# A change to a kernel

A Trainium2 kernel in Tile for eight cores. Each change is traced through the code before it is run; then its result is given, and at the end why.

## The inputs

From the reference program:

~~~python
kernel_name = 'mk_seq_postln_d1_jaxref_r4_c45933'
_drawn_inputs = setup_float32
def setup_float32(seed: int=0):
    np.random.seed(seed)
    _w = jnp.asarray
    def _L0_attn_setup():
        import jax, jax.numpy as jnp
        import numpy as np
        K_FACTOR = 0.5
        key = jax.random.key(0)
        k1, k2, k3, k4 = jax.random.split(key, 4)
        B, S, H, I = (1, 512, 1024, 2752)
        x = jax.random.normal(k1, (B, S, H), dtype=jnp.float32)
        w_gate = jax.random.normal(k2, (I, H), dtype=jnp.float32) * 0.02
        w_up = jax.random.normal(k3, (I, H), dtype=jnp.float32) * 0.02
        w_down = jax.random.normal(k4, (H, I), dtype=jnp.float32) * 0.02
        return {'x': x, 'w_gate': w_gate, 'w_up': w_up, 'w_down': w_down}
    _L0_attn_in = _L0_attn_setup()
    def _L0_ffn_setup():
        import jax, jax.numpy as jnp
        import numpy as np
        LORA_SCALING = 1.0 / 2.0
        def _qlora_linear(x, wq, A, B):
            w = jnp.tile(wq, (1, 4))
            base = x @ w.T
            lora = x @ A.T @ B.T
            return base + lora * LORA_SCALING
        key = jax.random.key(0)
        ks = jax.random.split(key, 10)
        d, h, r = (1024, 2752, 2)
        return {'x': jax.random.normal(ks[0], (16, 1, d), dtype=jnp.float32), 'w1q': jax.random.normal(ks[1], (h, d // 4), dtype=jnp.float32) * 0.02, 'a1': jax.random.normal(ks[2], (r, d), dtype=jnp.float32) * 0.02, 'b1': jax.random.normal(ks[3], (h, r), dtype=jnp.float32) * 0.02, 'w3q': jax.random.normal(ks[4], (h, d // 4), dtype=jnp.float32) * 0.02, 'a3': jax.random.normal(ks[5], (r, d), dtype=jnp.float32) * 0.02, 'b3': jax.random.normal(ks[6], (h, r), dtype=jnp.float32) * 0.02, 'w2q': jax.random.normal(ks[7], (d, h // 4), dtype=jnp.float32) * 0.02, 'a2': jax.random.normal(ks[8], (r, h), dtype=jnp.float32) * 0.02, 'b2': jax.random.normal(ks[9], (d, r), dtype=jnp.float32) * 0.02}
    _L0_ffn_in = _L0_ffn_setup()
    _d = {'L0_attn_x': _L0_attn_in['x'], 'L0_attn_w_gate': _L0_attn_in['w_gate'], 'L0_attn_w_up': _L0_attn_in['w_up'], 'L0_attn_w_down': _L0_attn_in['w_down'], 'L0_ffn_w1q': _L0_ffn_in['w1q'], 'L0_ffn_a1': _L0_ffn_in['a1'], 'L0_ffn_b1': _L0_ffn_in['b1'], 'L0_ffn_w3q': _L0_ffn_in['w3q'], 'L0_ffn_a3': _L0_ffn_in['a3'], 'L0_ffn_b3': _L0_ffn_in['b3'], 'L0_ffn_w2q': _L0_ffn_in['w2q'], 'L0_ffn_a2': _L0_ffn_in['a2'], 'L0_ffn_b2': _L0_ffn_in['b2']}
    _x0 = _d['L0_attn_x']
    _d['L0_attn_x'] = jax.random.normal(jax.random.fold_in(jax.random.key(0), 1), (2, 1024, 1024), dtype=_x0.dtype)
    del _x0
    return _d
def setup_float32(seed=0):
    import zlib
    import numpy as np
    out = dict(_drawn_inputs(seed))
    spreads = {}
    factors = {'L0_ffn_a1': 8.0,
     'L0_ffn_b1': 8.0,
     'L0_ffn_a3': 8.0,
     'L0_ffn_b3': 8.0,
     'L0_ffn_a2': 8.0,
     'L0_ffn_b2': 8.0}
    for name, (base, spread) in spreads.items():
        noise = np.random.default_rng([zlib.crc32(name.encode()), seed]).standard_normal(out[name].shape)
        drawn = base * np.exp(spread * noise) if base else spread * noise
        out[name] = jnp.asarray(drawn.astype(out[name].dtype))
    for name, factor in factors.items():
        out[name] = (out[name] * factor).astype(out[name].dtype)
    return out
def setup_inputs():
    return {k: jnp.asarray(v).astype(jnp.bfloat16) for k, v in setup_float32(0).items()}
~~~

## The kernel

This version passes the check below.

~~~python
import concourse.bass as bass
import concourse.tile as tile
from concourse import mybir
from concourse.libnrt import PhysicalAddress, get_dma_mask_from_physical, logical_to_physical_core_id
from concourse.masks import make_identity
BF = mybir.dt.bfloat16
F32 = mybir.dt.float32
ALU = mybir.AluOpType
ACTF = mybir.ActivationFunctionType
AX = mybir.AxisListType
ENG = mybir.EngineType
H = 1024
I = 2752
KEEP = I - int(0.5 * I)
NK = H // 128
GROUPS = [list(range(8))]
C1 = [min(c * 128, I - 128) for c in range(22)]
Q = I // 4
REM = Q - 5 * 128
RATIO, KAPPA = 0.774, 0.000543
DAMP = [1.0, 0.7, 0.5]
NCNT = 4
SUB = 2048
ZV = 1664
SENDERS = [[(1, 2, 4), (3, 5), (6, 7)], [(1,), (2, 4), (3, 5), (6,), (7,)]]
NWARM = 12
def slices(widths):
    o, res = 0, []
    for w in widths:
        res.append((o, w))
        o += w
    return res
GL = slices([128, 384, 512, 512, 512, 704])
GS = slices([128, 384, 512, 512, 512, 512, 192])
US = slices([768, 896, 1088])
WDS = [(0, 8), (8, 6), (14, 4), (18, 4)]
def input_shard_spec():
    return {"L0_attn_x": ("core_a", ("core_b", "hbm"), None)}
def kernel(tc, ins, outs):
    nc = tc.nc
    V, S, G, PE = nc.vector, nc.scalar, nc.gpsimd, nc.tensor
    x = ins["L0_attn_x"][0]
    wg, wu, wd = ins["L0_attn_w_gate"], ins["L0_attn_w_up"], ins["L0_attn_w_down"]
    w1, w3, w2 = ins["L0_ffn_w1q"], ins["L0_ffn_w3q"], ins["L0_ffn_w2q"]
    out = outs[0].rearrange("b s h -> (b s) h")
    pid = nc.sync.partition_id()
    RB = I * 12 + 128
    UPO = 2 * RB
    with (
        tc.sbuf_pool(name="const", bufs=1) as cp,
        tc.sbuf_pool(name="wA", bufs=1) as wA,
        tc.sbuf_pool(name="act", bufs=1) as ap,
        tc.sbuf_pool(name="lp", bufs=1) as lp,
        tc.sbuf_pool(name="small", bufs=1) as sp,
        tc.sbuf_pool(name="sgp", bufs=2) as sgp,
        tc.tile_pool(name="pmm", bufs=6, space=bass.MemoryType.PSUM) as pmm,
        tc.tile_pool(name="ptr", bufs=2, space=bass.MemoryType.PSUM) as ptr,
        tc.manual_schedule(engines={ENG.PE, ENG.SP, ENG.DVE, ENG.Activation}),
    ):
        xT = cp.tile([128, NK, 256], BF, name="xT")
        nc.sync.dma_start_transpose(xT[:], x[:, :])
        wgT, wuT = [], []
        for n, (i0, w) in enumerate(GL):
            t = wA.tile([128, NK, w], BF, name=f"wg{n}", offset=i0 * 16)
            nc.sync.dma_start_transpose(t[:], wg[i0 : i0 + w, :])
            wgT.append(t)
        for n, (i0, w) in enumerate(US):
            t = wA.tile([128, NK, w], BF, name=f"wu{n}", offset=I * 16 + i0 * 16)
            nc.sync.dma_start_transpose(t[:], wu[i0 : i0 + w, :])
            wuT.append(t)
        warm = cp.tile([128, 512], BF, name="warm")
        V.memset(warm[:], 0.0)
        psw = pmm.tile([128, 512], F32, name="mm")
        for _ in range(NWARM):
            PE.matmul(psw[:], warm[:, :128], warm[:], start=True, stop=True)
        ident = cp.tile([128, 128], BF, name="ident")
        make_identity(nc, ident[:])
        mhalf = cp.tile([128, 1], F32, name="mhalf")
        G.memset(mhalf[:], -0.5)
        iotan = cp.tile([128, 8], F32, name="iotan")
        G.iota(iotan[:], pattern=[[1, 8]], base=0, channel_multiplier=0, allow_small_or_imprecise_dtypes=True)
        G.tensor_scalar(iotan[:], iotan[:], -1.0, -0.5, ALU.mult, ALU.add)
        a2z = ap.tile([32, I], BF, name="a2z", offset=UPO)
        a13n = ap.tile([128, H], BF, name="a13n", offset=UPO + 5504)
        b2z = ap.tile([128, 8, 128], BF, name="b2z", offset=UPO + 5504 + 2048)
        bzs = [lp.tile([86, 8, 128], BF, name=f"bz{n}", offset=7552 + 2048 * n) for n in range(4)]
        bn = sp.tile([86, 2, 64], BF, name="bn")
        b2n = sp.tile([128, 8, 2], BF, name="b2n")
        V.memset(a13n[:], 0.0)
        for q in range(4):
            S.dma_start(a13n[32 * q : 32 * q + 2, :], ins["L0_ffn_a1" if q < 2 else "L0_ffn_a3"][:, :])
        V.memset(a2z[:], 0.0)
        S.dma_start(b2n[:], ins["L0_ffn_b2"].rearrange("(p j) r -> p j r", p=128))
        S.dma_start(a2z[0:2, :], ins["L0_ffn_a2"][:, :])
        for j in range(2):
            S.dma_start(bn[:, j, :], ins[("L0_ffn_b1", "L0_ffn_b3")[j]].rearrange("(p j) r -> p (j r)", p=86))
        V.memset(b2z[:], 0.0)
        for n in range(4):
            V.memset(bzs[n][:], 0.0)
        a2r = sp.tile([32, 4 * REM], BF, name="a2r")
        V.tensor_copy(a2r[:].rearrange("r (c i) -> r c i", c=4), a2z[:].rearrange("r (c i) -> r c i", c=4)[:, :, 640:Q])
        for q in range(4):
            V.tensor_copy(b2z[:, :, 32 * q : 32 * q + 2], b2n[:])
        for n in range(4):
            for q in range(4):
                V.tensor_copy(bzs[n][:, :, 32 * q : 32 * q + 2], bn[:, q // 2, n * 16 : n * 16 + 16].rearrange("p (j r) -> p j r", r=2))
        aT = cp.tile([128, NK, 128], BF, name="aT")
        a2T = cp.tile([128, 6, 4, 32], BF, name="a2T")
        bT = lp.tile([128, I], BF, name="bT", offset=0)
        b2T = lp.tile([128, H], BF, name="b2T", offset=5504)
        def small_factors(part):
            pt = ptr.tile([128, 8, 128], BF, name="tr")
            if part == 0:
                for k in range(NK):
                    PE.transpose(pt[:, k, :], a13n[:, k * 128 : k * 128 + 128], ident[:])
                S.activation(aT[:], pt[:], ACTF.Copy)
            elif part == 1:
                for j in range(8):
                    PE.transpose(pt[:, j, :], b2z[:, j, :], ident[:])
                S.activation(b2T[:].rearrange("r (p j) -> r j p", j=8), pt[:], ACTF.Copy)
            elif part == 2:
                for m in range(5):
                    for c in range(4):
                        PE.transpose(pt[:, m, c * 32 : c * 32 + 32], a2z[:, c * Q + m * 128 : c * Q + m * 128 + 128], ident[:32, :32])
                for p in range(2):
                    PE.transpose(pt[: 2 * REM, 5, p * 32 : p * 32 + 32], a2r[:, 2 * REM * p : 2 * REM * p + 2 * REM], ident[:32, :32])
                S.activation(a2T[:, 0:5].rearrange("p m c r -> p m (c r)"), pt[:, 0:5, :], ACTF.Copy)
                S.activation(a2T[: 2 * REM, 5, 0:2].rearrange("p c r -> p (c r)"), pt[: 2 * REM, 5, 0:64], ACTF.Copy)
            else:
                n = part - 3
                for j in range(8):
                    PE.transpose(pt[:, j, :86], bzs[n][:, j, :], ident[:86, :86])
                S.activation(bT[:].rearrange("r (p j) -> r j p", j=32)[:, n * 8 : n * 8 + 8, :], pt[:, :, :86], ACTF.Copy)
        s32 = [ap.tile([128, I], F32, name=f"s32_{r}", offset=r * RB) for r in range(2)]
        ab = [ap.tile([128, I], F32, name=f"ab_{r}", offset=r * RB + I * 4) for r in range(2)]
        junk = [ap.tile([128, I], BF, name=f"junk_{r}", offset=r * RB + I * 8) for r in range(2)]
        asum = [sp.tile([128, len(GS)], F32, name=f"asum_{r}") for r in range(2)]
        T = [sp.tile([128, NCNT + 1], F32, name=f"T_{r}") for r in range(2)]
        C = [sp.tile([128, NCNT + 1], F32, name=f"C_{r}") for r in range(2)]
        Cp = sp.tile([128, 4], F32, name="Cp")
        Sa = sp.tile([128, 2], F32, name="Sa")
        km = [sp.tile([128, 4], F32, name=f"km_{r}") for r in range(2)]
        kk = sp.tile([128, 4], F32, name="kk")
        tm = sp.tile([128, 4], F32, name="tm")
        mean = [sp.tile([128, 1], F32, name=f"mean_{r}") for r in range(2)]
        def count(r, lo, hi, t, c):
            if r == 0:
                V.tensor_scalar(junk[0][:, lo:hi], ab[0][:, lo:hi], t, None, ALU.is_ge, ALU.add, accum_out=c)
            else:
                S.activation(junk[1][:, lo:hi], ab[1][:, lo:hi], ACTF.Sign, bias=t, accum_out=c)
        def newton(r, i):
            if r == 0:
                V.scalar_tensor_tensor(T[0][:, i + 1 : i + 2], C[0][:, i : i + 1], km[0][:, i : i + 1], tm[:, i : i + 1], ALU.mult, ALU.add)
                if i + 1 < NCNT:
                    G.tensor_add(tm[:, i + 1 : i + 2], T[0][:, i + 1 : i + 2], kk[:, i + 1 : i + 2])
            else:
                d = sp.tile([128, 1], F32, name=f"d{i}")
                G.tensor_mul(d[:], C[1][:, i : i + 1], km[1][:, i : i + 1])
                G.tensor_add(T[1][:, i + 1 : i + 2], T[1][:, i : i + 1], d[:])
        def half_count(t, s, c):
            S.activation(junk[0][:, SUB // 2 : SUB], ab[0][:, SUB // 2 : SUB], ACTF.Sign, scale=-1.0, bias=t, accum_out=s)
            count(0, 0, SUB // 2, t, c)
        def gate(n, r):
            i0, w = GS[n]
            m = max(m for m, (o, _) in enumerate(GL) if o <= i0)
            o = i0 - GL[m][0]
            ps = pmm.tile([128, 512], F32, name="mm")
            for k in range(NK):
                PE.matmul(ps[:, :w], xT[:, k, r * 128 : r * 128 + 128], wgT[m][:, k, o : o + w], start=k == 0, stop=k == NK - 1)
            S.activation(s32[r][:, i0 : i0 + w], ps[:, :w], ACTF.Silu)
        def absolute(n, r):
            i0, w = GS[n]
            V.scalar_tensor_tensor(ab[r][:, i0 : i0 + w], s32[r][:, i0 : i0 + w], -1.0, s32[r][:, i0 : i0 + w], ALU.mult, ALU.max, accum_out=asum[r][:, n : n + 1])
        SCALE = [KAPPA / SUB * (I / SUB)] + [KAPPA / SUB * d for d in DAMP]
        SMALL = {0: (0, 1), 1: (2,)}
        for n in range(5):
            for r in range(2):
                gate(n, r)
                absolute(n, r)
            for part in SMALL.get(n, ()):
                small_factors(part)
        for r in range(2):
            V.reduce_sum(mean[r][:], asum[r][:, 0:5], axis=AX.X)
            (V if r == 0 else G).tensor_scalar(T[r][:, 0:1], mean[r][:], (RATIO if r == 0 else -RATIO) / SUB, None, ALU.mult)
            for i in range(4):
                G.tensor_scalar(km[r][:, i : i + 1], mean[r][:], SCALE[i] * (1.0 if r == 0 else -0.5), None, ALU.mult)
        G.tensor_scalar(kk[:, 0:1], km[0][:, 0:1], -SUB / 4.0, None, ALU.mult)
        G.tensor_scalar(kk[:, 1:4], km[0][:, 1:4], -float(KEEP), None, ALU.mult)
        G.tensor_add(tm[:, 0:1], T[0][:, 0:1], kk[:, 0:1])
        half_count(T[0][:, 0:1], Sa[:, 0:1], Cp[:, 0:1])
        V.scalar_tensor_tensor(C[0][:, 0:1], Sa[:, 0:1], -0.5, Cp[:, 0:1], ALU.mult, ALU.add)
        newton(0, 0)
        half_count(T[0][:, 1:2], Sa[:, 1:2], Cp[:, 0:1])
        V.tensor_scalar(Cp[:, 3:4], Sa[:, 1:2], -0.5, SUB / 4.0, ALU.mult, ALU.add)
        for n in (5, 6):
            i0, w = GS[n]
            gate(n, 0)
            absolute(n, 0)
            count(0, i0, i0 + w, T[0][:, 1:2], Cp[:, n - 4 : n - 3])
            gate(n, 1)
            S.activation(ab[1][:, i0 : i0 + w], s32[1][:, i0 : i0 + w], ACTF.Abs)
        V.reduce_sum(C[0][:, 1:2], Cp[:], axis=AX.X)
        count(1, 0, SUB, T[1][:, 0:1], C[1][:, 0:1])
        newton(1, 0)
        upT = ap.tile([128, 22, 256], BF, name="upT", offset=UPO)
        def up(c2):
            ps = pmm.tile([128, 512], F32, name="mm")
            for j in range(2):
                i0 = C1[2 * c2 + j]
                n = max(n for n, (o, w) in enumerate(US) if o <= i0)
                o = i0 - US[n][0]
                for k in range(NK):
                    PE.matmul(ps[:, j * 256 : j * 256 + 256], wuT[n][:, k, o : o + 128], xT[:, k, :], start=k == 0, stop=k == NK - 1)
            S.activation(upT[:, 2 * c2 : 2 * c2 + 2, :], ps[:].rearrange("p (j r) -> p j r", j=2), ACTF.Copy)
        names = ("f2", "sg", "be", "u", "spc", "vs", "thr")
        fs = [{nm: sp.tile([128, 1], F32, name=f"{nm}{r}") for nm in names} for r in range(2)]
        z = [ap.tile([128, I], F32, name=f"z{r}", offset=r * RB + I * 8) for r in range(2)]
        sm = [None, None]
        tt = [None, None]
        def finish_a(r):
            m = fs[r]
            if r == 0:
                t, c = T[0][:, NCNT : NCNT + 1], C[0][:, NCNT : NCNT + 1]
                E = V
            else:
                t = sp.tile([128, 1], F32, name="t1")
                c = sp.tile([128, 1], F32, name="c1")
                E = G
                G.tensor_scalar(t[:], T[1][:, NCNT : NCNT + 1], -1.0, None, ALU.mult)
                G.tensor_scalar(c[:], C[1][:, NCNT : NCNT + 1], 0.5, I / 2 + 0.25, ALU.mult, ALU.add)
                G.tensor_scalar(c[:], c[:], 8388608.0, -8388608.0, ALU.add, ALU.add)
                t, c = t[:], c[:]
            tt[r] = t
            E.tensor_scalar(m["f2"][:], c, float(KEEP), -2.0, ALU.is_gt, ALU.mult)
            E.tensor_scalar(m["sg"][:], m["f2"][:], 1.0, None, ALU.add)
            E.tensor_scalar(m["be"][:], m["f2"][:], t, -1.0, ALU.mult, ALU.mult)
            if r == 0:
                V.tensor_scalar(z[r][:, :ZV], ab[r][:, :ZV], m["sg"][:], m["be"][:], ALU.mult, ALU.add)
                S.activation(z[r][:, ZV:], ab[r][:, ZV:], ACTF.Identity, scale=m["sg"][:], bias=m["be"][:])
            else:
                S.activation(z[r][:], ab[r][:], ACTF.Identity, scale=m["sg"][:], bias=m["be"][:])
            G.tensor_scalar(m["u"][:], c, 0.5 - KEEP, m["sg"][:], ALU.add, ALU.mult)
            G.tensor_scalar(m["spc"][:], m["u"][:], 0.5, t, ALU.is_equal, ALU.mult)
        def finish_b(r):
            m, t = fs[r], tt[r]
            v8 = sp.tile([128, 8], F32, name=f"v8{r}")
            o8 = sp.tile([128, 8], F32, name=f"o8{r}")
            V.scalar_tensor_tensor(z[r][:], z[r][:], t, z[r][:], ALU.is_lt, ALU.mult)
            V.max(v8[:], z[r][:])
            V.scalar_tensor_tensor(o8[:], iotan[:], m["u"][:], v8[:], ALU.is_equal, ALU.mult, accum_out=m["vs"][:])
            V.tensor_scalar(m["vs"][:], m["vs"][:], m["sg"][:], m["be"][:], ALU.mult, ALU.add)
            V.tensor_add(m["thr"][:], m["vs"][:], m["spc"][:])
            sm[r] = ap.tile([128, I], BF, name=f"sm_{r}", offset=r * RB + I * 8)
        def mask(r, g):
            cs = slice(g * 1024, min(g * 1024 + 1024, I))
            V.scalar_tensor_tensor(sm[r][:, cs], ab[r][:, cs], fs[r]["thr"][:], s32[r][:, cs], ALU.is_ge, ALU.mult)
        c2 = 0
        for i in range(1, NCNT + 1):
            up(c2)
            up(c2 + 1)
            c2 += 2
            if i < NCNT:
                newton(0, i)
                count(0, 0, I, T[0][:, i + 1 : i + 2], C[0][:, i + 1 : i + 2])
            if i > 1:
                newton(1, i - 1)
            count(1, 0, I, T[1][:, i : i + 1], C[1][:, i : i + 1])
            if i == NCNT - 1:
                finish_a(0)
                finish_b(0)
        finish_a(1)
        while c2 < 11:
            up(c2)
            c2 += 1
        hT = [ap.tile([128, 22, 128], BF, name=f"hT_{r}", offset=r * RB + I * 10) for r in range(2)]
        def masked_h(r, g):
            rs_ = slice(r * 128, r * 128 + 128)
            c0 = g * 8
            nch = min(8, 22 - c0)
            pt = ptr.tile([128, 8, 128], BF, name="tr")
            for j in range(nch):
                PE.transpose(pt[:, j, :], sm[r][:, C1[c0 + j] : C1[c0 + j] + 128], ident[:])
            if g < 2:
                mask(r, g + 1)
            V.tensor_mul(hT[r][:, c0 : c0 + nch, :], pt[:, :nch, :], upT[:, c0 : c0 + nch, rs_])
        wdT = []
        for n, (c0, nch) in enumerate(WDS):
            t = wA.tile([128, nch, H], BF, name=f"wd{n}", offset=c0 * H * 2)
            full = min(nch, 21 - c0)
            nc.sync.dma_start_transpose(t[:, 0:full, :], wd[:, c0 * 128 : c0 * 128 + full * 128])
            if full < nch:
                nc.sync.dma_start_transpose(t[:, full : full + 1, :], wd[:, I - 128 : I])
                G.memset(t[0:64, full, :], 0.0)
            wdT.append(t)
        off = 22 * H * 2
        w13T, w13r = [], []
        for j, w in enumerate((w1, w3)):
            t = wA.tile([128, 2, I], BF, name=f"w13_{j}", offset=off)
            off += 2 * I * 2
            nc.sync.dma_start_transpose(t[:], w[:, :])
            w13T.append(t)
            t = wA.tile([128, 2, 4 * REM], BF, name=f"w13r_{j}", offset=off)
            off += 2 * 4 * REM * 2
            for k in range(2):
                G.tensor_copy(t[:, k].rearrange("p (c i) -> p c i", c=4), w13T[j][:, k].rearrange("p (c i) -> p c i", c=4)[:, :, 640:Q])
            w13r.append(t)
        w2T = wA.tile([128, 6, H], BF, name="w2T", offset=off)
        nc.sync.dma_start_transpose(w2T[:, 0:5, :], w2[:, 0:640])
        w2last = wA.tile([128, 1, H], BF, name="w2last", offset=off + 6 * H * 2)
        nc.sync.dma_start_transpose(w2last[:], w2[:, Q - 128 : Q])
        for j in range(2):
            nc.sync.dma_start(w2T[j * REM : j * REM + REM, 5, :], w2last[128 - REM : 128, 0, :])
        def layernorm(dst, pa, nm):
            st = sp.tile([128, 2, 6], F32, name=f"st{nm}")
            for h in range(2):
                V.bn_stats(st[:, h, :], pa[h][:])
            mv = sp.tile([128, 2], F32, name=f"mv{nm}")
            V.bn_aggr(mv[:], st[:])
            rs = sp.tile([128, 1], F32, name=f"rs{nm}")
            nb = sp.tile([128, 1], F32, name=f"nb{nm}")
            G.tensor_scalar(rs[:], mv[:, 1:2], 1e-5, None, ALU.add)
            G.tensor_tensor(rs[:], rs[:], mhalf[:], ALU.pow)
            V.tensor_scalar(nb[:], mv[:, 0:1], rs[:], -1.0, ALU.mult, ALU.mult)
            V.tensor_scalar(dst[:, 0:512], pa[0][:], mv[:, 0:1], rs[:], ALU.subtract, ALU.mult)
            S.activation(dst[:, 512:1024], pa[1][:], ACTF.Identity, scale=rs[:], bias=nb[:])
        def residual(pa, srcT, r):
            for k in range(NK):
                PE.matmul(pa[k // 4][:, k % 4 * 128 : k % 4 * 128 + 128], srcT[:, k, r * 128 : r * 128 + 128], ident[:], start=False, stop=k % 4 == 3, skip_group_check=True)
        yb = [ap.tile([128, H], BF, name=f"yb{r}", offset=r * RB + I * 4) for r in range(2)]
        def down(r, pa, cs):
            for c in cs:
                n = max(n for n, (c0, _) in enumerate(WDS) if c0 <= c)
                for h in range(2):
                    PE.matmul(pa[h][:], hT[r][:, c, :], wdT[n][:, c - WDS[n][0], h * 512 : h * 512 + 512], start=c == 0, stop=False, skip_group_check=True)
        yT = lp.tile([128, NK, 256], BF, name="yT", offset=7552)
        yf = sp.tile([128, 2, 256], BF, name="yf")
        l13 = sp.tile([128, 256], BF, name="l13")
        h2 = [ap.tile([128, 6, 4, 128], BF, name=f"h2_{r}", offset=r * RB + I * 8) for r in range(2)]
        ff = [ap.tile([128, 6, 2, 128], BF, name=f"f{r}", offset=r * RB + I * 8 + 6144) for r in range(2)]
        def fold(r):
            rs_ = slice(r * 128, r * 128 + 128)
            pt = ptr.tile([128, 8, 128], BF, name="tr")
            for k in range(NK):
                PE.transpose(pt[:, k, :], yb[r][:, k * 128 : k * 128 + 128], ident[:])
            with nc.allow_low_precision(reason="fold to bf16"):
                V.tensor_reduce(yf[:, :, rs_], pt[:].rearrange("p (c j) r -> p j r c", j=2), axis=AX.X, op=ALU.add)
            S.activation(yT[:, :, rs_], pt[:], ACTF.Copy)
        bTr = sp.tile([128, 4 * REM], BF, name="bTr")
        def lora13(r):
            rs_ = slice(r * 128, r * 128 + 128)
            pl = ptr.tile([128, 128], F32, name="tr")
            for k in range(NK):
                PE.matmul(pl[:], aT[:, k, :], yT[:, k, rs_], start=k == 0, stop=k == NK - 1)
            S.activation(l13[:, rs_], pl[:], ACTF.Copy, scale=0.5)
        def gate_up(r, dq, mid=None):
            rs_ = slice(r * 128, r * 128 + 128)
            banks = [pmm.tile([128, 512], F32, name="mm") for _ in range(4)]
            def units(b):
                m = 2 * dq + b % 2
                if m < 5:
                    return 128, w13T[b // 2], bT, [slice(c * Q + m * 128, c * Q + m * 128 + 128) for c in range(4)]
                return 2 * REM, w13r[b // 2], bTr, [slice(2 * p * REM, 2 * p * REM + 2 * REM) for p in range(2)]
            for b in (0, 2, 1, 3):
                pp, w, _, us = units(b)
                for c, is_ in enumerate(us):
                    for k in range(2):
                        PE.matmul(banks[b][:pp, c * 128 : c * 128 + 128], w[:, k, is_], yf[:, k, rs_], start=(c == 0 and k == 0), stop=False, skip_group_check=True)
            if mid is not None:
                mid()
            for c in range(4):
                for b in (0, 2, 1, 3):
                    pp, _, bt, us = units(b)
                    if c < len(us):
                        PE.matmul(banks[b][:pp, c * 128 : c * 128 + 128], bt[32 * b : 32 * b + 32, us[c]], l13[32 * b : 32 * b + 32, rs_], start=False, stop=c == len(us) - 1, tile_position=(32 * b, 0), skip_group_check=True)
            for p in range(2):
                pp, nu = (128, 4) if 2 * dq + p < 5 else (2 * REM, 2)
                sg = sgp.tile([128, 512], BF, name="sg")
                S.activation(sg[:pp, : nu * 128], banks[p][:pp, : nu * 128], ACTF.Silu)
                V.tensor_mul(h2[r][:pp, 2 * dq + p, :nu], sg[:pp, : nu * 128].rearrange("p (c r) -> p c r", c=nu), banks[2 + p][:pp, : nu * 128].rearrange("p (c r) -> p c r", c=nu))
            if dq < 2:
                ms = slice(2 * dq, 2 * dq + 2)
                V.tensor_add(ff[r][:, ms], h2[r][:, ms, 0:2], h2[r][:, ms, 2:4])
                V.tensor_add(ff[r][:, ms, 0], ff[r][:, ms, 0], ff[r][:, ms, 1])
            else:
                V.tensor_add(ff[r][:, 4], h2[r][:, 4, 0:2], h2[r][:, 4, 2:4])
                V.tensor_add(ff[r][:, 4, 0], ff[r][:, 4, 0], ff[r][:, 4, 1])
                V.tensor_add(ff[r][: 2 * REM, 5, 0], h2[r][: 2 * REM, 5, 0], h2[r][: 2 * REM, 5, 1])
        l2 = [sp.tile([128, 128], BF, name=f"l2_{r}") for r in range(2)]
        def down2(r, pa, pl2, ms, first):
            for m in ms:
                pp, nu = (128, 4) if m < 5 else (2 * REM, 2)
                for c in range(nu):
                    PE.matmul(pl2[32 * c : 32 * c + 32, :], a2T[:pp, m, c], h2[r][:pp, m, c], start=m == 0, stop=m == (5 if c < 2 else 4), tile_position=(0, 32 * c))
            if 5 in ms:
                S.activation(l2[r][:], pl2[:], ACTF.Copy, scale=0.5)
            for h in range(2):
                for m in ms:
                    pp = 128 if m < 5 else 2 * REM
                    PE.matmul(pa[h][:], ff[r][:pp, m, 0], w2T[:pp, m, h * 512 : h * 512 + 512], start=m == 0, stop=False, skip_group_check=True)
                if first:
                    for k in range(4 * h, 4 * h + 4):
                        PE.matmul(pa[h][:, k % 4 * 128 : k % 4 * 128 + 128], yT[:, k, r * 128 : r * 128 + 128], ident[:], start=False, stop=False, skip_group_check=True)
                if 5 in ms:
                    PE.matmul(pa[h][:], l2[r][:], b2T[:, h * 512 : h * 512 + 512], start=False, stop=True, skip_group_check=True)
        def finish(r, pa, cc):
            mine = ap.tile([128, H], BF, name=f"mine{r}", offset=r * RB + 5632)
            layernorm(mine, pa, f"b{r}")
            rows = out.rearrange("(R t p) f -> t p R f", t=2, p=128)[r]
            nc.sync.dma_start(rows[:, 0], mine[:], cond=pid == 0)
            groups = SENDERS[r]
            recv = cc.sems[: len(groups)] if r == 0 else cc.sems[len(SENDERS[0]) :]
            for arm in tc.SwitchCoreId([ENG.Pool], n=256):
                rank = arm.logical % 8
                phys = [logical_to_physical_core_id(arm.logical - rank + i, arm.node_id_4, trn_type="TRN2") for i in range(8)]
                masks = [get_dma_mask_from_physical(p, phys[0]) for p in phys]
                for sem, ranks in zip(recv, groups):
                    if rank in ranks:
                        root = PhysicalAddress.from_phys(phys[0])
                        cc.remote_dma(every[r][:, rank, :], mine[:], remote_sem=sem, pid=root.pnc, routing_id=root.rid, dma_engine_mask=masks[rank])
                    elif rank == 0:
                        cc.wait_inc(sem, sum(masks[i].bit_count() for i in ranks), acquire=[every[r][:, i, :] for i in ranks])
            for ranks in groups:
                for i in ranks:
                    nc.sync.dma_start(rows[:, i], every[r][:, i], cond=pid == 0)
        pa0 = [pmm.tile([128, 512], F32, name="mm") for _ in range(2)]
        mask(0, 0)
        masked_h(0, 0)
        masked_h(0, 1)
        masked_h(0, 2)
        finish_b(1)
        mask(1, 0)
        down(0, pa0, range(0, 14))
        small_factors(3)
        small_factors(4)
        down(0, pa0, range(14, 18))
        small_factors(5)
        small_factors(6)
        S.activation(bTr[:].rearrange("r (c i) -> r c i", c=4), bT[:].rearrange("r (c i) -> r c i", c=4)[:, :, 640:Q], ACTF.Copy)
        down(0, pa0, range(18, 20))
        masked_h(1, 0)
        masked_h(1, 1)
        down(0, pa0, range(20, 22))
        masked_h(1, 2)
        residual(pa0, xT, 0)
        layernorm(yb[0], pa0, "a0")
        pa1 = [pmm.tile([128, 512], F32, name="mm") for _ in range(2)]
        down(1, pa1, range(0, 18))
        fold(0)
        down(1, pa1, range(18, 22))
        residual(pa1, xT, 1)
        lora13(0)
        layernorm(yb[1], pa1, "a1")
        every = [wA.tile([128, 8, H], BF, name=f"every{r}", offset=r * 8 * H * 2) for r in range(2)]
        with tc.collective(replica_groups=GROUPS, shared_outs=[e[:] for e in every], sems=sum(map(len, SENDERS))) as cc:
            cc.wait_entry_barrier(synchronizes=[e[:] for e in every])
            gate_up(0, 0)
            gate_up(0, 1)
            fold(1)
            gate_up(0, 2, mid=lambda: lora13(1))
            gate_up(1, 0)
            pb0 = [ptr.tile([128, 512], F32, name="tr") for _ in range(2)]
            pl0 = pmm.tile([128, 512], F32, name="mm")
            down2(0, pb0, pl0[:, :128], range(0, 4), True)
            down2(0, pb0, pl0[:, :128], range(4, 6), False)
            finish(0, pb0, cc)
            gate_up(1, 1)
            gate_up(1, 2)
            pb1 = [ptr.tile([128, 512], F32, name="tr") for _ in range(2)]
            pl1 = pmm.tile([128, 512], F32, name="mm")
            down2(1, pb1, pl1[:, :128], range(0, 4), True)
            down2(1, pb1, pl1[:, :128], range(4, 6), False)
            finish(1, pb1, cc)
~~~

## The check

Each version is built for the chip and then run in the instruction-level simulator with its race detector on. The run must end, and the outputs must be finite and agree with the reference within bounds. A version can fail by a data race, a semaphore race, a deadlock, NaN or inf, wrong values, a read of memory that it has not written, or a refusal by the build. The simulator fills memory that was never written with NaN and refuses most reads of bytes that still belong to an earlier tile. Tile gives a tile its slot at its first write; tiles of one tag take their slots in the order in which the code first writes them, while other ready work may be reordered; a deadlock over slots is found when the kernel is built.

## Change 1, to the kernel above

~~~diff
--- before.py
+++ after.py
@@ -70,6 +70,8 @@
             wuT.append(t)
         warm = cp.tile([128, 512], BF, name="warm")
         V.memset(warm[:], 0.0)
+        dummy = sp.tile([1, 8], F32, name="dummy")
+        V.memset(dummy[:], 0.0)
         psw = pmm.tile([128, 512], F32, name="mm")
         for _ in range(NWARM):
             PE.matmul(psw[:], warm[:, :128], warm[:], start=True, stop=True)
@@ -86,21 +88,23 @@
         bzs = [lp.tile([86, 8, 128], BF, name=f"bz{n}", offset=7552 + 2048 * n) for n in range(4)]
         bn = sp.tile([86, 2, 64], BF, name="bn")
         b2n = sp.tile([128, 8, 2], BF, name="b2n")
-        V.memset(a13n[:], 0.0)
-        for q in range(4):
-            S.dma_start(a13n[32 * q : 32 * q + 2, :], ins["L0_ffn_a1" if q < 2 else "L0_ffn_a3"][:, :])
-        V.memset(a2z[:], 0.0)
-        S.dma_start(b2n[:], ins["L0_ffn_b2"].rearrange("(p j) r -> p j r", p=128))
-        S.dma_start(a2z[0:2, :], ins["L0_ffn_a2"][:, :])
         for j in range(2):
             S.dma_start(bn[:, j, :], ins[("L0_ffn_b1", "L0_ffn_b3")[j]].rearrange("(p j) r -> p (j r)", p=86))
+        S.dma_start(b2n[:], ins["L0_ffn_b2"].rearrange("(p j) r -> p j r", p=128))
+        V.memset(a13n[:], 0.0)
+        G.memset(a2z[:], 0.0)
+        for j in range(2):
+            src = ins[("L0_ffn_a1", "L0_ffn_a3")[j]]
+            S.dma_start(a13n[64 * j : 64 * j + 64, :].rearrange("(q p) h -> q p h", p=32)[:, 0:2, :], src.rearrange("(o p) h -> o p h", o=1).broadcast_to((2, 2, H)))
+        S.dma_start(a2z[0:2, :], ins["L0_ffn_a2"][:, :])
+        S.activation(dummy[:], dummy[:], ACTF.Silu)
         V.memset(b2z[:], 0.0)
         for n in range(4):
             V.memset(bzs[n][:], 0.0)
+        for q in range(4):
+            V.tensor_copy(b2z[:, :, 32 * q : 32 * q + 2], b2n[:])
         a2r = sp.tile([32, 4 * REM], BF, name="a2r")
         V.tensor_copy(a2r[:].rearrange("r (c i) -> r c i", c=4), a2z[:].rearrange("r (c i) -> r c i", c=4)[:, :, 640:Q])
-        for q in range(4):
-            V.tensor_copy(b2z[:, :, 32 * q : 32 * q + 2], b2n[:])
         for n in range(4):
             for q in range(4):
                 V.tensor_copy(bzs[n][:, :, 32 * q : 32 * q + 2], bn[:, q // 2, n * 16 : n * 16 + 16].rearrange("p (j r) -> p j r", r=2))
@@ -172,7 +176,7 @@
             i0, w = GS[n]
             V.scalar_tensor_tensor(ab[r][:, i0 : i0 + w], s32[r][:, i0 : i0 + w], -1.0, s32[r][:, i0 : i0 + w], ALU.mult, ALU.max, accum_out=asum[r][:, n : n + 1])
         SCALE = [KAPPA / SUB * (I / SUB)] + [KAPPA / SUB * d for d in DAMP]
-        SMALL = {0: (0, 1), 1: (2,)}
+        SMALL = {0: (0, 1, 2), 1: (3, 4)}
         for n in range(5):
             for r in range(2):
                 gate(n, r)
@@ -264,10 +268,10 @@
                 count(0, 0, I, T[0][:, i + 1 : i + 2], C[0][:, i + 1 : i + 2])
             if i > 1:
                 newton(1, i - 1)
-            count(1, 0, I, T[1][:, i : i + 1], C[1][:, i : i + 1])
             if i == NCNT - 1:
                 finish_a(0)
                 finish_b(0)
+            count(1, 0, I, T[1][:, i : i + 1], C[1][:, i : i + 1])
         finish_a(1)
         while c2 < 11:
             up(c2)
@@ -342,9 +346,9 @@
             pt = ptr.tile([128, 8, 128], BF, name="tr")
             for k in range(NK):
                 PE.transpose(pt[:, k, :], yb[r][:, k * 128 : k * 128 + 128], ident[:])
+            S.activation(yT[:, :, rs_], pt[:], ACTF.Copy)
             with nc.allow_low_precision(reason="fold to bf16"):
                 V.tensor_reduce(yf[:, :, rs_], pt[:].rearrange("p (c j) r -> p j r c", j=2), axis=AX.X, op=ALU.add)
-            S.activation(yT[:, :, rs_], pt[:], ACTF.Copy)
         bTr = sp.tile([128, 4 * REM], BF, name="bTr")
         def lora13(r):
             rs_ = slice(r * 128, r * 128 + 128)
@@ -430,8 +434,6 @@
         finish_b(1)
         mask(1, 0)
         down(0, pa0, range(0, 14))
-        small_factors(3)
-        small_factors(4)
         down(0, pa0, range(14, 18))
         small_factors(5)
         small_factors(6)
@@ -454,8 +456,8 @@
         with tc.collective(replica_groups=GROUPS, shared_outs=[e[:] for e in every], sems=sum(map(len, SENDERS))) as cc:
             cc.wait_entry_barrier(synchronizes=[e[:] for e in every])
             gate_up(0, 0)
+            fold(1)
             gate_up(0, 1)
-            fold(1)
             gate_up(0, 2, mid=lambda: lora13(1))
             gate_up(1, 0)
             pb0 = [ptr.tile([128, 512], F32, name="tr") for _ in range(2)]
~~~

### Trace

1. Hunks in diff order.
 - `dummy` [1, 8] fp32 in `sp`, with a DVE memset.
 - Loads: `bn` and `b2n` move first. The `a2z` memset moves to Pool. Four `a13n` DMAs become two with a broadcast source and a split partition axis. A `Silu` on `dummy` is added. The `b2z` copies precede the `a2r` copy.
 - `SMALL` becomes `{0: (0, 1, 2), 1: (3, 4)}`; tag `tr`, tiles `a2T`, `bT`.
 - `count(1, …)` moves after `finish_a(0)`/`finish_b(0)` at i = 3; touches `junk[1]`, `C[1]`.
 - `fold`: the ScalarE copy precedes the DVE reduce on one `tr` bank.
 - `small_factors(3)` and `(4)` leave the down section.
 - `fold(1)` moves before `gate_up(0, 1)`.

2. `dummy`: `V.memset(dummy[:], 0.0)` writes all 8 elements before `S.activation(dummy[:], dummy[:], ACTF.Silu)`. The operation is in place, same shape, fp32 in SBUF, legal on ScalarE. The cross-engine edge is tracked by the tile. DVE reaches that memset after only the `warm` memset, so ScalarE cannot be stuck on it. The 32 bytes are negligible: the large pools sum to about 88064 (`wA`) + 77568 (`ap`) + 15744 (`lp`) plus roughly 16 KiB, well below 208 KiB.

3. Pool memset of `a2z`: shape [32, 2752] bf16 in SBUF, which Pool may write. Readers are the DMA into rows 0:2, the `a2r` copy and the part 2 transposes, each later in the code. Could Pool's free order leave ScalarE's DMA issue waiting forever? The memset has no inputs, and `a2z` has no earlier tenant at UPO. Pool's preceding work, such as `make_identity` and `iota`, needs nothing from ScalarE. No cycle exists.

4. DMA destination: `a13n[64 * j : 64 * j + 64, :].rearrange("(q p) h -> q p h", p=32)[:, 0:2, :]`. For j = 0, q in {0, 1} and p in {0, 1} name partitions 0, 1, 32, 33; for j = 1, 64, 65, 96, 97. The old loop wrote `32 * q : 32 * q + 2` for q = 0..3, the same eight rows, with `a1` for q < 2 and `a3` otherwise. The source [1, 2, H] broadcast to (2, 2, H) repeats rows 0, 1 for each q. A repeated source is allowed, and no destination element is named twice.

5. Is the partition split addressable? Dim 0 steps 32 partitions and dim 1 steps one partition. The Trainium skill's page "DMA: Bandwidth & Descriptors" warns that an SBUF-side DMA pattern whose non-leading dim steps whole partitions builds and runs, but the silicon takes the partition from dim 0 only. On a chip, p = 1 would then run on inside partition 0's row, past `a13n`'s 2048 bytes into `b2z` at UPO + 7552, and LoRA row 1 would stay zero. This is the one serious access.

6. Does the check meet that hazard? The page "SBUF — State Buffer" says that the flat `partition * row + element` indexing reads such a step as a move to another partition, and sets the chip's behaviour apart from it. The check compares simulator outputs. Under the flat reading step 4's rows are exactly right; under the chip's reading the values are wrong. The printed lines do not say which reading the simulator takes, so this stays open as a real risk of F. A refusal is also possible, though the page says that the form builds.

7. Remaining loads on DVE: `b2z` is memset, then its copies wait for `b2n`; `a2r` waits for the Pool memset and the `a2z` DMA; the `bzs` copies wait for `bn`. All those DMAs are issued on ScalarE before its first gate `Silu`. The `a13n` DMAs wait for the DVE memset of `a13n`, which precedes every DVE wait on a DMA. The order is acyclic.

8. `SMALL`. After gates n = 0, parts 0, 1, 2 take `tr` slots 0, 1, 0; after n = 1, parts 3, 4 take 1, 0. Part 2 needs part 0's `S.activation(aT[:], …)`, which ScalarE issues after the n = 0 `Silu`s and waits only for PE transposes. Part 2 reads `a2z` and `a2r`, both written in step 7. Part 3 reads `bzs[0]`, part 4 `bzs[1]`, filled before any `absolute` on DVE.

9. Early `bT`: parts 3 and 4 write j groups 0:8 and 8:16; 5 and 6 later write 16:24 and 24:32. `bT` owns `lp` bytes 0..5504, `b2T` 5504..7552, `bzs` from 7552. Nothing else holds 0..5504 in between. `bTr` reads `bT` only after part 6. `yT` at 7552..11648 replaces `bz0` and `bz1`, whose last reads are now earlier. `a2z`, `a13n` and `b2z` are consumed before `upT` first writes UPO. These moves shorten lifetimes.

10. Count move, i = 1, 2: only the order as before. At i = 3, `newton(0, 3)` writes T[0] column 4 and `count(0, …)` writes C[0] column 4, the columns that `finish_a(0)` reads. ScalarE then runs the `z[0][:, ZV:]` activation, waiting for DVE's `sg` and `be`; those wait for the DVE count, not for `count(1)`. `finish_b(0)` waits for that activation and Pool's `u`, `spc`. `newton(1, 2)` precedes and needs only the i = 2 count. At i = 4, `newton(1, 3)` reads C[1] column 3, written by the moved count. `z[0]` and `junk[1]` lie in different RB regions. The chain closes without a loop.

11. `fold` swap: both engines read the same `tr` bank. Could they collide? Tile serialises two engines on one PSUM bank, now ScalarE first. Neither output feeds the other (`yT`, `yf`), so values are unchanged.

12. `fold(1)` earlier: it reads `yb[1]`, completed by `layernorm(yb[1], pa1, "a1")` before the collective. `tr` order is fold(0), lora13(0), fold(1), lora13(1), then two `pb0`; fold(1)'s slot is released by fold(0)'s two readers. `gate_up(0, 0)` holds four `mm` banks, freed by its `Silu` and `tensor_mul`, issued before fold(1)'s work on those engines. `gate_up(0, 1)` reads `yf[:, :, 0:128]` and `l13[:, 0:128]`, disjoint from fold(1)'s columns 128:256. `lora13(1)` still follows fold(1).

13. Weighing: every scheduling move closes. The riskiest access is the split-partition destination. Under the flat indexing, `[:, 0:2, :]` with `p=32` names the eight intended rows; under the chip's reading, wrong values would follow, with a refusal next. The forecast leans narrowly to a pass.

Verdict before the run: it passes the check (chance of passing: 56 in 100).

### Result

The version read memory that it had not written, or went out of bounds.

~~~text
concourse.bass_interp.WorkerFailure: Worker process crashed during simulation: 1 (exit code 1), 2 (exit code 1), 3 (exit code 1), 4 (exit code 1), 5 (exit code 1), 6 (exit code 1), 7 (exit code 1), 8 (exit code 1)
Worker 1 raised ValueError: a13n_170: access pattern [[32768, 2], [1, 2048]] at element offset 0, with 2-byte elements, spans bytes [0, 4096) of each partition, counted from the tensor's first byte there, but the tensor's bytes there are [0, 2048). On trn2 a run past the end does not wrap into the next partition: it lands on whatever is allocated after the tensor in the same one. Keep the access inside the tensor, or allocate one tensor that covers the whole range
(The other workers' errors are in this exception's `raised`, and on stderr.)
~~~

## Trying a fix

Step 5 found this access and step 6 left its outcome open. In the message, 32768 elements are 32 rows of 1024; `p` and `h` merged into `[1, 2048]`, 4096 bytes against `a13n`'s 2048. The repair must reach row 1 through dim 0.

~~~diff
--- before.py
+++ after.py
@@ -94,7 +94,6 @@
         V.memset(a13n[:], 0.0)
         G.memset(a2z[:], 0.0)
-        for j in range(2):
-            src = ins[("L0_ffn_a1", "L0_ffn_a3")[j]]
-            S.dma_start(a13n[64 * j : 64 * j + 64, :].rearrange("(q p) h -> q p h", p=32)[:, 0:2, :], src.rearrange("(o p) h -> o p h", o=1).broadcast_to((2, 2, H)))
+        for q in range(4):
+            S.dma_start(a13n[32 * q : 32 * q + 2, :], ins["L0_ffn_a1" if q < 2 else "L0_ffn_a3"][:, :])
         S.dma_start(a2z[0:2, :], ins["L0_ffn_a2"][:, :])
         S.activation(dummy[:], dummy[:], ACTF.Silu)
~~~

Each of the four DMAs names two adjacent partitions through dim 0 and 1024 elements inside each row, exactly the form that passed before. The rows still follow the DVE memset, and the new load order stays. No tile or byte is added. The remaining risk is a second fault behind this one, in the earlier `SMALL` parts, the moved count or the earlier `fold(1)`; their slots and dependencies close on paper, so a pass is likely. Chance of passing: 90 in 100.

The patched version passed the check.

The pass bears out that the split-partition destination was the fault, and shows the scheduling moves passing together; no hunk was tested alone, and the patched version was not run on a chip. The patch cures the fault. It gives up the merge of four `a13n` loads into two and the broadcast source. No other printed load splits its SBUF partition axis.

## Why change 1 failed

The deciding rule, stated by the Trainium skill's "DMA: Bandwidth & Descriptors", is that only dim 0 selects the partition; later steps run on inside its row. Before the change, `a13n[32 * q : 32 * q + 2, :]` was safe because its two adjacent partitions were dim 0 itself. A chip would be harmed: the page reports such data landing in unrelated bytes of the same partition, and `b2z` is placed there.

The trace in hindsight. Step 6 went wrong. Step 5 had the fault: p = 1 "would then run on inside partition 0's row, past `a13n`'s 2048 bytes". Step 6 then treated the flat `partition * row + element` reading as one the check might use, and step 13 leaned to a pass on it. The skill's "SBUF — State Buffer" page names that flat reading only to say that the chip does not follow it. An access that leaves its tensor is out of bounds, the outcome that the result names, yet step 6 weighed only wrong values and a refusal.

Step 4 counted eight correct rows by the flat reading alone. Step 9 ended with "These moves shorten lifetimes", which holds for `bz0` and `bz1` but not for `bT`: it is first written earlier and read as late as before, so its lifetime grows. Nothing else holds its bytes meanwhile, so no overlap follows. Step 3 listed the DMA into rows 0:2 of `a2z` among the readers; that DMA writes `a2z`, so it is ordered after the memset as a second write, and the step's conclusion stands.

To carry over. When a DMA's SBUF side is rearranged so that a non-leading dim still steps partitions, work out the span of the dims after dim 0, steps included, and compare it with the tensor's bytes per partition; if it is longer, the access leaves the tensor.
